# A change to a kernel

A Trainium2 kernel in raw Bass. Each change is traced through the code before it is run; then its result is given, and at the end why.

## The inputs

The reference program's inputs, by name, type and shape:

~~~text
x: float32 [4, 256, 128]
ctx_1024: float32 [4, 256, 128]
mask_BxSxS2_bk1: bool [4, 256, 256]
L0_attn_w_kv_down: float32 [128, 128]
L0_attn_w_kv_up: float32 [128, 2048]
L0_attn_w_q: float32 [128, 1024]
L0_attn_w_out: float32 [1024, 128]
L0_xattn_Wq_c: float32 [128, 128]
L0_xattn_bq_c: float32 [128]
L0_xattn_Wk_s: float32 [128, 128]
L0_xattn_bk_s: float32 [128]
L0_xattn_Wv_s: float32 [128, 128]
L0_xattn_bv_s: float32 [128]
L0_xattn_Wq_s: float32 [128, 128]
L0_xattn_bq_s: float32 [128]
L0_xattn_Wk_c: float32 [128, 128]
L0_xattn_bk_c: float32 [128]
L0_xattn_Wv_c: float32 [128, 128]
L0_xattn_bv_c: float32 [128]
L0_xattn_Wg: float32 [128, 256]
L0_xattn_bg: float32 [128]
L0_ffn_wqkv: float32 [2, 128, 1536]
L0_ffn_q_scale: float32 [2, 64]
L0_ffn_k_scale: float32 [2, 64]
L0_ffn_wo: float32 [2, 512, 128]
L0_ffn_ln_g: float32 [2, 128]
L0_ffn_ln_b: float32 [2, 128]
L0_ffn_w1: float32 [2, 128, 682]
L0_ffn_b1: float32 [2, 682]
L0_ffn_w2: float32 [2, 341, 128]
L0_ffn_b2: float32 [2, 128]
L1_attn_ln_g: float32 [128]
L1_attn_ln_b: float32 [128]
L1_attn_W_in: float32 [512, 128]
L1_attn_conv_w: float32 [256, 4]
L1_attn_conv_b: float32 [256]
L1_attn_W_x: float32 [40, 256]
L1_attn_W_dt: float32 [256, 8]
L1_attn_dt_bias: float32 [256]
L1_attn_A_log: float32 [256, 16]
L1_attn_D: float32 [256]
L1_attn_W_out: float32 [128, 256]
L1_xattn_W_q: float32 [128, 128]
L1_xattn_b_q: float32 [128]
L1_xattn_W_k: float32 [128, 128]
L1_xattn_b_k: float32 [128]
L1_xattn_W_v: float32 [128, 128]
L1_xattn_b_v: float32 [128]
L1_xattn_W_out: float32 [128, 128]
L1_xattn_b_out: float32 [128]
L1_ffn_w1: float32 [512, 128]
L1_ffn_conv_w: float32 [512, 1, 3]
L1_ffn_conv_b: float32 [512]
L1_ffn_w2: float32 [128, 512]
L2_attn_in_proj_weight: float32 [384, 128]
L2_attn_in_proj_bias: float32 [384]
L2_attn_rel_pos_keys: float32 [33, 128]
L2_attn_out_w: float32 [128, 128]
L2_attn_out_b: float32 [128]
L2_xattn_wq: float32 [128, 128]
L2_xattn_bq: float32 [128]
L2_xattn_wk: float32 [128, 128]
L2_xattn_bk: float32 [128]
L2_xattn_wo: float32 [128, 128]
L2_xattn_bo: float32 [128]
L2_ffn_gate_w: float32 [8, 128]
L2_ffn_w_gate: float32 [8, 128, 176]
L2_ffn_w_up: float32 [8, 128, 176]
L2_ffn_w_down: float32 [8, 176, 128]
L2_ffn_sw_gate: float32 [128, 176]
L2_ffn_sw_up: float32 [128, 176]
L2_ffn_sw_down: float32 [176, 128]
L2_ffn_shared_gate_w: float32 [1, 128]
L3_attn_Wq: float32 [128, 128]
L3_attn_Wk: float32 [128, 128]
L3_attn_Wv: float32 [128, 128]
L3_attn_Wo: float32 [128, 128]
L3_attn_slopes: float32 [16]
L3_xattn_Wq: float32 [128, 1024]
L3_xattn_Wk: float32 [128, 1024]
L3_xattn_Wv: float32 [128, 1024]
L3_xattn_Wo: float32 [1024, 128]
L3_xattn_bo: float32 [128]
L3_ffn_shared_up: float32 [512, 128]
L3_ffn_shared_gate: float32 [512, 128]
L3_ffn_shared_down: float32 [128, 512]
L3_ffn_routed_up: float32 [7, 512, 128]
L3_ffn_routed_gate: float32 [7, 512, 128]
L3_ffn_routed_down: float32 [7, 128, 512]
L3_ffn_router_w: float32 [7, 128]
~~~

## The kernel

This version passes the check below. Parts that the changes do not touch are left out, as marked.

~~~python
import numpy as np
import concourse.bass as bass
from concourse import mybir
from contextlib import ExitStack
F32 = mybir.dt.float32
BF16 = mybir.dt.bfloat16
U8 = mybir.dt.uint8
ALU = mybir.AluOpType
ACT = mybir.ActivationFunctionType
AX = mybir.AxisListType
P = 128
B, S = 4, 256
# ... lines 13 to 17 left out
        self.sem, self.before, self.per = sem, before, per
    def at(self, it, k, ahead=0):
        return it * self.per + (self.before + ahead * self.per + k)
# ... lines 21 to 27 left out
        before = self.total[name]
# ... lines 29 to 32 left out
        self.sem, self.totals, self.name = sem, totals, name
        self.before, self.k, self.it, self.loops, self.per = 0, 0, None, 0, 0
# ... lines 35 to 66 left out
        self.PS = ctx.enter_context(nc.psum_tensor("PS", [P, 8, 512], F32))
# ... lines 68 to 139 left out
class Attention:
    H = 16
    def __init__(self, c, D, wq, wk, wv, wo, kv, wlat=None, causal=None, mask=None,
                 bq=None, bk=None, bv=None, bo=None, headmask=None):
        self.c, self.D, self.kv, self.causal, self.mask = c, D, kv, causal, mask
        self.wq, self.wk, self.wv, self.wo, self.wlat = wq, wk, wv, wo, wlat
        self.bq, self.bk, self.bv, self.bo, self.headmask = bq, bk, bv, bo, headmask
        self.hpc = 2 if D == 64 else 4
        self.M = P // self.hpc
        self.NC = self.H // self.hpc
        self.scale = float(D) ** -0.5
        self.qk_jobs = 8 if D == 64 else 1
        self.v_jobs = 4 if D == 64 else 1
        self.NPT = 4 if D == 64 else 8
        self.ybank = 5 if D == 64 else 6
# ... lines 155 to 161 left out
        self.qp_done = s("qp_done", self.qk_jobs)
        self.vp_done = s("vp_done", self.v_jobs)
        self.k_ev = s("k_ev", self.qk_jobs)
        self.q_ev = s("q_ev", self.qk_jobs if D == 64 else self.H)
        self.q_dve = s("q_dve", 8, 1) if D == 8 else None
        self.v_ev = s("v_ev", self.v_jobs)
        self.mask_ready = s("mask_ready", 1) if mask is not None else None
        self.qm_ready = s("qm_ready", 1, 1) if D == 8 else None
# ... lines 170 to 181 left out
        self.XB, self.CB, self.LT = t(0, 256), t(256, 256), t(512, 256)
        self.MB = t(768, 256).bitcast(BF16).rearrange("p (a b) -> p a b", a=2)
        self.QZ = t(1024, 16, 256)
# ... lines 185 to 190 left out
        self.qm, self.qb = t(11376, 16), t(11392, 16)
        if D == 64:
# ... lines 193 to 220 left out
    def tensor(self, pe):
        c, PS = self.c, self.c.PS
        pe.wait_ge(self.x_ready.sem, self.x_ready.at(0, 2))
        src = self.LT if self.wlat is not None else self.XB if self.kv == "x" else self.CB
        def latent(it, d):
            pe.wait_ge(self.src_ready.sem, self.src_ready.at(it, 1, d))
            pe.matmul(PS[:, 4, 0:256], self.wlat, self.XB, start=True, stop=True).then_inc(self.lat_done.sem, 1)
# ... lines 228 to 231 left out
        def queries(it, d, q, bank):
            pe.matmul(PS[:, bank, 0:256], self.wq[:, q * P:(q + 1) * P], self.XB, start=True, stop=True)\
                .then_inc(self.qp_done.sem, 1)
# ... lines 235 to 242 left out
        def scores(it, h, prev):
            if self.D == 64:
                if h % 2 == 0:
                    pe.wait_ge(self.k_ev.sem, self.k_ev.at(it, h // 2 + 1))
                    pe.wait_ge(self.q_ev.sem, self.q_ev.at(it, h // 2 + 1))
                keys = self.KT[:, h // 2, :]
            else:
                if h == 0:
                    pe.wait_ge(self.k_ev.sem, self.k_ev.at(it, 1))
                if prev:
                    pe.wait_ge(self.q_ev.sem, self.q_ev.at(it, h + 1))
                elif h < 8:
                    pe.wait_ge(self.q_ev.sem, self.q_ev.at(0, 2 * h + 2))
                else:
                    pe.wait_ge(self.q_dve.sem, self.q_dve.at(0, h - 7))
# ... lines 258 to 260 left out
            for col, t, n in self.spans():
                masked = self.causal is not None or self.mask is not None
                ins = pe.matmul(PS[:, h % 2, col:col + n], self.QZ[:, h, t * P:(t + 1) * P], keys[:, 0:n],
# ... lines 264 to 279 left out
                for r in range(self.hpc):
                    h = (k * self.hpc + r) % self.H
                    o = PS[r * self.M:(r + 1) * self.M, 6 + k % 2, 0:256]
                    pt = self.PT[:, h % self.NPT, kt * 256:kt * 256 + 256]
                    if self.causal is not None and kt == 1:
                        o, pt = o[:, 128:256], pt[:, 0:128]
                    ins = pe.matmul(o, self.V[:, kt, h * self.M:(h + 1) * self.M], pt,
                                    start=(kt == 0), stop=(kt == 1), skip_group_check=True)
            ins.then_inc(self.o_done.sem, 1)
        def output(it):
            pe.wait_ge(self.o_ev.sem, self.o_ev.at(it, 0))
            for t in range(2):
                for k in range(self.NC):
                    ins = pe.matmul(PS[:, self.ybank, t * P:(t + 1) * P], self.OT[:, k, t * P:(t + 1) * P],
                                    self.wo[:, k, :], start=(k == 0), stop=(k == self.NC - 1))
            ins.then_inc(self.y_done.sem, 1)
        def part(it, prev, cur, nxt):
            for s in range(16):
                if cur:
                    if prev or s >= 2:
                        pe.wait_ge(self.e_done.sem, self.e_done.at(it, s - 1))
                    scores(it, s, prev)
                h = s - 3
                if (h < 0 and prev) or (h >= 0 and cur):
                    if prev or h >= 2:
                        pe.wait_ge(self.pt_ev.sem, self.pt_ev.at(it, h - 1))
                    transposes(it, h)
                k = self.chunk_after(s, 4)
                if k is not None and ((k < 0 and prev) or (k >= 0 and cur)):
                    if self.D == 8 and k == 0 and prev:
                        pe.wait_ge(self.z_ready.sem, self.z_ready.at(it, 0))
                    if self.D == 8 and k == 0:
                        pe.wait_ge(self.v_ev.sem, self.v_ev.at(it, 1))
                    if self.D == 64 and k in (0, 4):
                        pe.wait_ge(self.v_ev.sem, self.v_ev.at(it, 2 if k == 0 else 4))
                    if prev or k >= 2:
                        pe.wait_ge(self.o_ev.sem, self.o_ev.at(it, k - 1))
                    values(it, k)
                if self.D == 64:
                    if cur and s == 4:
                        pe.wait_ge(self.k_ev.sem, self.k_ev.at(it, 8))
                        values_of(it, 0, 2, 4)
                    if cur and s == 5:
                        pe.wait_ge(self.q_ev.sem, self.q_ev.at(it, 8))
                        values_of(it, 0, 3, 5)
                    if prev and s == 6:
                        if cur:
                            pe.wait_ge(self.v_ev.sem, self.v_ev.at(it, 4))
                        output(it)
                    if nxt:
                        if s == 6:
                            pe.wait_ge(self.v_ev.sem, self.v_ev.at(it, 3))
                        if s == 6 and self.wlat is not None:
                            latent(it, 1)
                        q = s - 8
                        if q == 0:
                            pe.wait_ge(self.v_ev.sem, self.v_ev.at(it, 4))
                            pe.wait_ge(self.src_ready.sem, self.src_ready.at(it, 1, 1))
                            if prev:
                                pe.wait_ge(self.z_ready.sem, self.z_ready.at(it, 0))
                        if q >= 0:
                            if q >= 1:
                                pe.wait_ge(self.k_ev.sem, self.k_ev.at(it, q, 1))
                            if q == 5:
                                pe.wait_ge(self.v_ev.sem, self.v_ev.at(it, 1, 1))
                            keys(it, 1, q, 4)
                            if q >= 1:
                                pe.wait_ge(self.q_ev.sem, self.q_ev.at(it, q, 1))
                            if q == 7:
                                pe.wait_ge(self.v_ev.sem, self.v_ev.at(it, 2, 1))
                            queries(it, 1, q, 5)
                        if s == 12:
                            pe.wait_ge(self.k_ev.sem, self.k_ev.at(it, 5, 1))
                            values_of(it, 1, 0, 4)
                        if s == 14:
                            pe.wait_ge(self.q_ev.sem, self.q_ev.at(it, 7, 1))
                            values_of(it, 1, 1, 5)
                else:
                    if prev and s == 5:
                        output(it)
# ... lines 360 to 370 stand in the diff
            latent(0, 0)
        else:
            pe.wait_ge(self.src_ready.sem, self.src_ready.at(0, 1))
        for q in range(self.qk_jobs):
            bank = 4 + 2 * (q % 2)
            if q >= 2:
                pe.wait_ge(self.k_ev.sem, self.k_ev.at(0, q - 1))
            keys(0, 0, q, bank)
            if self.D == 8:
# ... lines 380 to 385 stand in the diff
            values_of(0, 0, 0, 4)
            pe.wait_ge(self.q_ev.sem, self.q_ev.at(0, 7))
            values_of(0, 0, 1, 5)
            pe.wait_ge(self.q_ev.sem, self.q_ev.at(0, 8))
        self.parts(pe, part)
    def scalar(self, a):
        c, PS = self.c, self.c.PS
        a.wait_ge(self.x_ready.sem, self.x_ready.at(0, 2))
        def source(it, d):
            if self.kv == "ctx":
                a.activation(self.CB, c.CT[:, bass.ds(it * S + d * S, S)], ACT.Copy)
            a.activation(self.XB, c.XT[:, bass.ds(it * S + d * S, S)], ACT.Copy).then_inc(self.src_ready.sem, 1)
        def latent(it, d):
            a.wait_ge(self.lat_done.sem, self.lat_done.at(it, 1, d))
            a.activation(self.LT, PS[:, 4, 0:256], ACT.Copy).then_inc(self.lat_ev.sem, 1)
        def keys(it, d, q, bank):
            a.wait_ge(self.kp_done.sem, self.kp_done.at(it, q + 1, d))
            if self.D == 8:
                a.wait_ge(self.vp_done.sem, self.vp_done.at(it, 1, d))
            src = PS[:, bank, 0:256]
            if self.bk is None:
                ins = a.activation(self.KT[:, q, :], src, ACT.Copy)
            else:
                ins = a.activation(self.KT[:, q, :], src, ACT.Identity, bias=self.bk, scale=1.0)
            ins.then_inc(self.k_ev.sem, 1)
        def head_queries(h, inc=1):
            a.activation(self.QZ[:, h, :], PS[:, 5, 0:256], ACT.Identity, bias=self.qb[:, h:h + 1],
                         scale=self.qm[:, h:h + 1]).then_inc(self.q_ev.sem, inc)
        def exps(it, h):
            a.wait_ge(self.mx_done.sem, self.mx_done.at(it, h + 1))
            for col, t, n in self.spans():
                ins = a.activation(self.Pr[:, h % 4, col:col + n], PS[:, h % 2, col:col + n], ACT.Exp,
                                   bias=self.nm[:, h, t:t + 1], scale=1.0, accum_out=self.ss[:, h, t:t + 1])
            ins.then_inc(self.e_done.sem, 1)
        def part(it, prev, cur, nxt):
            for s in range(16):
                if cur:
                    if prev or s >= 4:
                        a.wait_ge(self.t_done.sem, self.t_done.at(it, s - 3))
                    exps(it, s)
                k = self.chunk_after(s, 5)
                if k is not None and ((k < 0 and prev) or (k >= 0 and cur)):
                    a.wait_ge(self.o_done.sem, self.o_done.at(it, k + 1))
                    if k == 0 and prev:
                        a.wait_ge(self.y_done.sem, self.y_done.at(it, 0))
                    a.activation(self.OT[:, k % self.NC, :], PS[:, 6 + k % 2, 0:256], ACT.Copy)\
                        .then_inc(self.o_ev.sem, 1)
                if nxt and self.D == 64:
                    if s == 5:
                        a.wait_ge(self.vp_done.sem, self.vp_done.at(it, 4))
                        source(it, 1)
                    if s == 6 and self.wlat is not None:
                        latent(it, 1)
                    if s >= 8:
                        keys(it, 1, s - 8, 4)
                if nxt and self.D == 8:
                    if s == 0:
                        source(it, 1)
                    if s == 2:
                        a.wait_ge(self.qp_done.sem, self.qp_done.at(it, 1, 1))
                        head_queries(0)
                        head_queries(1)
                    if s >= 2:
                        head_queries(s)
                    if s == 15:
                        keys(it, 1, 0, 4)
        source(0, 0)
        if self.wlat is not None:
            latent(0, 0)
        for q in range(self.qk_jobs):
            keys(0, 0, q, 4 + 2 * (q % 2))
        if self.D == 8:
            a.wait_ge(self.qm_ready.sem, self.qm_ready.at(0, 1))
            a.wait_ge(self.qp_done.sem, self.qp_done.at(0, 1))
            for h in range(8):
                head_queries(h, 2)
        self.parts(a, part)
    def vector(self, v):
        c, PS = self.c, self.c.PS
        v.wait_ge(self.x_ready.sem, self.x_ready.at(0, 2))
        if self.causal is not None:
            v.tensor_copy(c.CMB[:, :], self.causal)
        if self.D == 64:
            v.memset(self.QZ[0:64, 1:16:2, :], 0.0)
            v.memset(self.QZ[64:128, 0:16:2, :], 0.0)
        else:
            c.dve.link(v, v.tensor_scalar(self.qm, self.headmask, self.scale, None, ALU.mult))
# ... lines 473 to 481 stand in the diff
            v.tensor_scalar(self.MB, self.mask[:, bass.ds(it * 2 + 2 * d, 2), :], NEG, None, ALU.mult)\
                .then_inc(self.mask_ready.sem, 1)
        def queries(it, d, q, bank):
            v.wait_ge(self.qp_done.sem, self.qp_done.at(it, q + 1, d))
            src = PS[:, bank, 0:256]
            v.tensor_scalar(self.QZ[0:64, 2 * q, :], src[0:64], self.scale, None, ALU.mult)
            v.tensor_scalar(self.QZ[64:128, 2 * q + 1, :], src[64:128], self.scale, None, ALU.mult)\
                .then_inc(self.q_ev.sem, 1)
        def values_of(it, d, n, bank):
            v.wait_ge(self.vp_done.sem, self.vp_done.at(it, n + 1, d))
            h, t = divmod(n, 2)
            v.tensor_copy(self.V[:, t, h * 512:h * 512 + 512], PS[:, bank, :]).then_inc(self.v_ev.sem, 1)
        def small_values(it):
            v.wait_ge(self.vp_done.sem, self.vp_done.at(it, 1))
            for t in range(2):
                dst = self.V[:, t, 0:512].rearrange("p (h e) -> p h e", e=32)[:, :, 0:8]
                src = PS[:, 4, 256 + t * P:256 + (t + 1) * P].rearrange("p (h e) -> p h e", e=8)
                ins = v.tensor_tensor(dst, src, self.bv.rearrange("p (h e) -> p h e", e=8), ALU.add)
            ins.then_inc(self.v_ev.sem, 1)
        def maxima(it, h):
            v.wait_ge(self.s_done.sem, self.s_done.at(it, h + 1))
            if self.causal is not None:
                v.tensor_reduce(self.nm[:, h, 0:1], PS[:, h % 2, 0:128], AX.X, ALU.max, negate=True)
                ins = v.tensor_reduce(self.nm[:, h, 1:2], PS[:, h % 2, 128:384], AX.X, ALU.max, negate=True)
            else:
                ins = v.tensor_reduce(self.nm[:, h, :], two(PS[:, h % 2, :]), AX.X, ALU.max, negate=True)
            ins.then_inc(self.mx_done.sem, 1)
        def reciprocals(it, h):
            v.wait_ge(self.e_done.sem, self.e_done.at(it, h + 1))
            h %= self.H
            if self.causal is not None:
                v.reciprocal(self.ri[:, h, 0:2], self.ss[:, h, :])
                ins = v.reciprocal(self.ri[:, h, 2:3], self.ss[:, h, 1:2])
            else:
                ins = v.reciprocal(self.ri[:, h, 0:2], self.ss[:, h, :])
            ins.then_inc(self.r_done.sem, 1)
        def spread(it, h):
            v.wait_ge(self.t_done.sem, self.t_done.at(it, h + 1))
            w = self.width()
            v.tensor_copy(self.PT[:, h % self.NPT, 0:w], PS[:, 2 + h % 2, 0:w]).then_inc(self.pt_ev.sem, 1)
        def output(it):
            v.wait_ge(self.y_done.sem, self.y_done.at(it, 0))
            zt = c.Z[:, bass.ds(it * 2 - 2, 2), :]
            xt = c.X[:, bass.ds(it * 2 - 2, 2), :]
            y = two(PS[:, self.ybank, 0:256])
            if self.bo is None:
                v.tensor_tensor(zt, y, xt, ALU.add).then_inc(self.z_ready.sem, 1)
            else:
                c.dve.link(v, v.tensor_tensor(zt, y, xt, ALU.add))
                v.tensor_tensor(zt, zt, self.bo.unsqueeze(1).to_broadcast([P, 2, P]), ALU.add)\
                    .then_inc(self.z_ready.sem, 1)
        def part(it, prev, cur, nxt):
            def live(h):
                return (h < 0 and prev) or (h >= 0 and cur)
            for s in range(16):
                if cur:
                    maxima(it, s)
                if live(s - 1):
                    reciprocals(it, s - 1)
                h = s - 3
                if live(h):
                    if prev or h >= self.NPT:
                        v.wait_ge(self.o_done.sem, self.o_done.at(it, (h - self.NPT) // self.hpc + 1))
                    spread(it, h)
                if self.D == 64:
                    if cur and s in (4, 5):
                        values_of(it, 0, s - 2, s)
                    if prev and s == 6:
                        output(it)
                    if nxt and s >= 8:
                        queries(it, 1, s - 8, 5)
                    if nxt and s in (12, 14):
                        values_of(it, 1, (s - 12) // 2, 4 + (s - 12) // 2)
                    if nxt and s == 15 and self.mask is not None:
                        mask(it, 1)
                else:
                    if cur and s == 4:
                        if prev:
                            v.wait_ge(self.o_done.sem, self.o_done.at(it, 0))
                        small_values(it)
                    if prev and s == 5:
# ... lines 563 to 565 left out
        if self.D == 64:
# ... lines 567 to 618 left out
        c, PS = self.c, self.c.PS
# ... lines 620 to 657 left out
        c, PS = self.c, self.c.PS
# ... lines 659 to 670 left out
        c, PS = self.c, self.c.PS
# ... lines 672 to 786 left out
        c, PS = self.c, self.c.PS
# ... lines 788 to 818 left out
        c, PS = self.c, self.c.PS
# ... lines 820 to 835 left out
        c, PS = self.c, self.c.PS
# ... lines 837 to 887 left out
class TwoWay:
    def __init__(self, c, w, bq, bk, bv, wg, nbg):
# ... lines 890 to 894 left out
        self.q_ev = s("q_ev", 2)
# ... lines 896 to 912 left out
        self.XB, self.CB = t(0, 256), t(256, 256)
# ... lines 914 to 917 left out
        self.G, self.D, self.Y = t(4608, 256), t(4864, 256), t(5120, 256)
        self.nm, self.ss, self.ri = t(5400, 2, 2), t(5404, 2, 2), t(5408, 2, 2)
        self.nb = t(5412, 1)
    def tensor(self, pe):
        c, PS = self.c, self.c.PS
        with pe.Fori(0, B) as it:
            pe.wait_ge(self.src_ready.sem, self.src_ready.at(it, 1))
            for i in range(2):
                qs, ks = (self.XB, self.CB) if i == 0 else (self.CB, self.XB)
# ... lines 927 to 930 left out
            for i in range(2):
                ks = self.CB if i == 0 else self.XB
# ... lines 933 to 936 left out
            for i in range(2):
                pe.wait_ge(self.q_ev.sem, self.q_ev.at(it, i + 1))
# ... lines 939 to 964 left out
    def scalar(self, a):
        c, PS = self.c, self.c.PS
        a.wait_ge(self.x_ready.sem, self.x_ready.at(0, 2))
        with a.Fori(0, B) as it:
            a.activation(self.CB, c.CT[:, bass.ds(it * S, S)], ACT.Copy)
            a.activation(self.XB, c.XT[:, bass.ds(it * S, S)], ACT.Copy).then_inc(self.src_ready.sem, 1)
# ... lines 971 to 986 left out
    def vector(self, v):
        c, PS = self.c, self.c.PS
# ... lines 989 to 992 left out
        with v.Fori(0, B) as it:
            c.dve.enter(it)
            for i in range(2):
                v.wait_ge(self.qk_done.sem, self.qk_done.at(it, 2 * i + 1))
                v.tensor_scalar(self.Q[:, i, :], PS[:, 2 * i, 0:256], self.bq[:, i:i + 1], float(P) ** -0.5,
                                ALU.add, ALU.mult).then_inc(self.q_ev.sem, 1)
# ... lines 999 to 1017 left out
            link(v.tensor_tensor(self.D, self.O[:, 0, :], self.O[:, 1, :], ALU.subtract))
# ... lines 1019 to 1021 left out
            link(v.tensor_tensor(self.D, self.D, self.G, ALU.mult))
            v.tensor_tensor(self.Y, self.D, self.O[:, 1, :], ALU.add).then_inc(self.y_ready.sem, 1)
# ... lines 1024 to 1035 left out
class BandedAttention:
    H = 16
    def __init__(self, c, wq, wk, wv, wo, slopes, rel, band, headmask):
        self.c, self.wq, self.wk, self.wv, self.wo = c, wq, wk, wv, wo
# ... lines 1040 to 1044 left out
        self.q_done, self.q_ev = s("qp_done", 1), s("q_ev", 1)
# ... lines 1046 to 1060 left out
        self.XB, self.KT, self.QB = t(0, 256), t(256, 256), t(512, 256)
        self.QZ = t(768, 16, 256)
# ... lines 1063 to 1070 left out
    def tensor(self, pe):
        c, PS = self.c, self.c.PS
        with pe.Fori(0, B) as it:
            pe.wait_ge(self.src_ready.sem, self.src_ready.at(it, 1))
            pe.matmul(PS[:, 4, 0:256], self.wk, self.XB, start=True, stop=True).then_inc(self.k_done.sem, 1)
            pe.matmul(PS[:, 5, 0:256], self.wq, self.XB, start=True, stop=True).then_inc(self.q_done.sem, 1)
            pe.wait_ge(self.k_ev.sem, self.k_ev.at(it, 1))
            for w, (q0, k0) in enumerate(WINDOWS):
                ins = pe.matmul(PS[:, 4, w * P:(w + 1) * P], self.XB[:, k0:k0 + P], self.wv, start=True, stop=True)
            ins.then_inc(self.v_done.sem, 1)
            def scores(h):
# ... lines 1082 to 1085 left out
                for w, (q0, k0) in enumerate(WINDOWS):
                    ins = pe.matmul(PS[0:WIN_Q, h % 2, w * P:(w + 1) * P], self.QZ[:, h, q0:q0 + WIN_Q],
# ... lines 1088 to 1125 left out
    def scalar(self, a):
        c, PS = self.c, self.c.PS
        a.wait_ge(self.x_ready.sem, self.x_ready.at(0, 2))
        with a.Fori(0, B) as it:
            a.activation(self.XB, c.XT[:, bass.ds(it * S, S)], ACT.Copy).then_inc(self.src_ready.sem, 1)
# ... lines 1131 to 1152 left out
    def vector(self, v):
        c, PS = self.c, self.c.PS
# ... lines 1155 to 1161 left out
        with v.Fori(0, B) as it:
            c.dve.enter(it)
            v.wait_ge(self.q_done.sem, self.q_done.at(it, 1))
            v.tensor_scalar(self.QB, PS[:, 5, 0:256], 8.0 ** -0.5, None, ALU.mult).then_inc(self.q_ev.sem, 1)
# ... lines 1166 to 1198 left out
    def gpsimd(self, g):
        with g.Fori(0, B) as it:
            g.wait_ge(self.q_ev.sem, self.q_ev.at(it, 1))
            for k in range(4):
                g.tensor_tensor(self.QZ[:, 4 * k:4 * k + 4, :], self.QB.unsqueeze(1).to_broadcast([P, 4, 256]),
# ... lines 1204 to 1236 left out
        c, PS = self.c, self.c.PS
# ... lines 1238 to 1256 left out
        c, PS = self.c, self.c.PS
# ... lines 1258 to 1270 left out
        c, PS = self.c, self.c.PS
# ... lines 1272 to 1385 left out
        c, PS = self.c, self.c.PS
# ... lines 1387 to 1442 left out
        c, PS = self.c, self.c.PS
# ... lines 1444 to 1490 left out
        c, PS = self.c, self.c.PS
# ... lines 1492 to 1603 left out
class LocalLayer:
    KEYS = (0, 0, 64, 128)
    HID = (P, P, 85)
    def __init__(self, c, depth, wqkv, qs, ks, wo, lg, lb, w1, b1, w2, w2r, b2, tables, maskb):
# ... lines 1608 to 1664 left out
        self.QZ = t(6472, 8, 256)
# ... lines 1666 to 1684 left out
    def tensor(self, pe):
        c, PS = self.c, self.c.PS
# ... lines 1687 to 1711 left out
        def scores(it, k):
# ... lines 1713 to 1717 left out
            for w in range(4):
                for r in range(2):
                    ins = pe.matmul(PS[64 * r:64 * r + 64, k % 2, w * P:(w + 1) * P],
                                    self.QZ[:, 2 * k + r, w * 64:w * 64 + 64],
# ... lines 1722 to 1823 left out
        c, PS = self.c, self.c.PS
# ... lines 1825 to 1907 left out
    def vector(self, v):
        c, PS = self.c, self.c.PS
# ... lines 1910 to 1916 left out
        v.memset(self.QZ[0:64, 1:8:2, :], 0.0)
        v.memset(self.QZ[64:128, 0:8:2, :], 0.0)
# ... lines 1919 to 1929 left out
        def rotate(it, d, i):
# ... lines 1931 to 1937 left out
            qb = self.QB[:, i % 2, :].rearrange("p (h d) -> p h d", h=8)
# ... lines 1939 to 1941 left out
            v.tensor_tensor(qb[:, :, 0:32], q[:, :, 32:64], tb(64, 96), ALU.mult)
            v.tensor_tensor(qb[:, :, 32:64], q[:, :, 0:32], tb(96, 128), ALU.mult).then_inc(self.ab_done.sem, 1)
# ... lines 1944 to 1961 left out
        def turned(it, d, i):
# ... lines 1963 to 1965 left out
            if j == 0:
                v.tensor_copy(self.QZ[0:64, 0:8:2, t * P:(t + 1) * P], src[0:64])
                ins = v.tensor_copy(self.QZ[64:128, 1:8:2, t * P:(t + 1) * P], src[64:128])
# ... lines 1969 to 2170 left out
    table, at = {}, 0
# ... lines 2172 to 2180 left out
def build(nc, dram, tables, totals, names):
    with ExitStack() as ctx:
# ... lines 2183 to 2214 left out
        makers = {
            "L1a": lambda: Mamba(c, *(W(f"L1a_{n}") for n in ("g", "b", "win", "cw", "cb", "wdti", "wbc", "wdt", "bdt",
                                                             "alog", "D", "wout")), onehot),
# ... lines 2218 to 2336 left out
~~~

## The check

Each version is built for the chip and then run in the instruction-level simulator with its race detector on. The run must end, and the outputs must be finite and agree with the reference within bounds. A version can fail by a data race, a semaphore race, a deadlock, NaN or inf, wrong values, a read of memory that it has not written, or a refusal by the build. The simulator fills memory that was never written with NaN and refuses most reads of bytes that still belong to an earlier tile. The race detector takes semaphore waits and drains, with what follows from them, as order. Queue order serves between TensorE's matmuls and transposes, except in the row-tile case below; on another engine it does not order a compute instruction's write after an earlier compute instruction's read, whatever the distance. It also counts as data races, when nothing orders them, two engines on one PSUM bank and 32-partition quadrant, reads included; two matmuls from different row tiles of one tiling mode into one bank and quadrant; and two Pool instructions in which different Q7 cores both read or both write the same 16 partitions, the cores being counted from each operand's start partition. A wait on an engine's compute instruction covers its earlier compute instructions. Most reads of SBUF or PSUM bytes last written under another tensor's name are refused, padding included.

## Change 1, to the kernel above

~~~diff
--- before.py
+++ after.py
@@ -360,11 +360,11 @@
                     if nxt and s == 1:
                         pe.wait_ge(self.src_ready.sem, self.src_ready.at(it, 1, 1))
                         pe.wait_ge(self.q_ev.sem, self.q_ev.at(it, 16))
-                        if not prev:
-                            pe.wait_ge(self.q_dve.sem, self.q_dve.at(0, 8))
                         queries(it, 1, 0, 5)
                     if nxt and s == 6:
                         pe.wait_ge(self.v_ev.sem, self.v_ev.at(it, 1))
+                        if not prev:
+                            pe.wait_ge(self.q_dve.sem, self.q_dve.at(0, 8))
                         keys(it, 1, 0, 4)
                         small_values()
         if self.wlat is not None:
@@ -380,6 +380,8 @@
                 small_values()
             if q >= 2:
                 pe.wait_ge(self.q_ev.sem, self.q_ev.at(0, q - 1))
+            if self.D == 8:
+                pe.matmul(PS[:, 7, 0:256], self.wq, self.XB, start=True, stop=True)
             queries(0, 0, q, bank + 1)
         if self.D == 64:
             pe.wait_ge(self.k_ev.sem, self.k_ev.at(0, 7))
@@ -473,9 +475,9 @@
             v.tensor_scalar(self.qb, self.qm, self.bq, None, ALU.mult).then_inc(self.qm_ready.sem, 1)
             v.memset(self.V[:, :, :], 0.0)
             v.wait_ge(self.qm_ready.sem, self.qm_ready.at(0, 1))
-            v.wait_ge(self.q_ev.sem, self.q_ev.at(0, 16))
+            v.wait_ge(self.qp_done.sem, self.qp_done.at(0, 1))
             for h in range(8, 16):
-                v.tensor_scalar(self.QZ[:, h, :], PS[:, 5, 0:256], self.qm[:, h:h + 1], self.qb[:, h:h + 1],
+                v.tensor_scalar(self.QZ[:, h, :], PS[:, 7, 0:256], self.qm[:, h:h + 1], self.qb[:, h:h + 1],
                                 ALU.mult, ALU.add).then_inc(self.q_dve.sem, 1)
         c.dve.link(v, v.memset(self.nm[:, :, :], 0.0))
         def mask(it, d):
~~~

### Trace

1. The hunks, in order.
   - Hunk 1 (`tensor`, `part`, D == 8 branch): the wait on `q_dve` at 8, made when `prev` is false, moves from s == 1 (before `queries(it, 1, 0, 5)`, bank 5) to s == 6 (before `keys(it, 1, 0, 4)`, bank 4).
   - Hunk 2 (`tensor`, prologue, D == 8): a new unsignalled matmul of `self.wq` and `self.XB` into `PS[:, 7, 0:256]`, just before `queries(0, 0, q, bank + 1)`.
   - Hunk 3 (`vector`, prologue): the wait on `q_ev` at 16 becomes a wait on `qp_done` at 1, and heads 8 to 15 read bank 7, no longer bank 5.

2. Is the new matmul legal and its data present? For D == 8, `qk_jobs` is 1, so q = 0 and bank = 4. `queries` uses `self.wq[:, 0:128]`. Sixteen heads of 8 make 128 columns, so whole `self.wq` should be the same operand, though its maker is left out. The output is 256 fp32, 1 KiB, inside one 2 KiB bank. `XB` is written by `source(0, 0)`, and PE waits for `src_ready` directly or in `latent`. Start and stop are both true, so the group is closed and stale bits do not count. The operand closes.

3. Does DVE read bank 7 after it is filled? PE order is keys, small values, bank 7 matmul, then the bank 5 matmul with `.then_inc(self.qp_done.sem, 1)`. The Trainium skill's TensorE page states that matmuls start and complete in program order, and the check says that a wait covers earlier instructions. `qp_done.at(0, 1)` is the first count of this layer, from one engine. The next comes from `queries(it, 1, 0, 5)`, so no other increment substitutes for it. That order holds.

4. Do ACT and DVE now collide? ACT's `head_queries` reads `PS[:, 5, 0:256]` for heads 0 to 7; DVE reads bank 7 for heads 8 to 15. The PSUM page makes collisions a matter of bank and quadrant, and the banks differ. They write disjoint heads of `QZ`. `qm` and `qb` are read by both, written before `qm_ready`, for which ACT still waits and DVE still waits too.

5. Is bank 5 overwritten early now that the s == 1 wait is gone? Its only prologue reader is ACT, with eight increments of 2, total 16. PE retains `pe.wait_ge(self.q_ev.sem, self.q_ev.at(it, 16))`. At it = 0 that means all eight reads are over.

6. Can PE overwrite bank 7 while DVE still reads it? `values` uses bank `6 + k % 2`, so bank 7 first comes at k = 1, which needs heads 4 to 7. `chunk_after` is left out, but these heads must be transposed and spread first. Already at s = 2, PE waits for `e_done` at 1; ACT's `exps` for head 0 waited for `mx_done` at 1; DVE's `maxima(0, 0)` stands after the loop over heads 8 to 15. That chain covers all eight reads before s = 2. The DVE prologue comes before its parts, so nothing there depends on the moved wait.

7. Does anything else lose an order that the old DVE wait on `q_ev` gave? `small_values` on DVE at s == 4 reads bank 4, which ACT's `keys` also read. PE's `scores` at h == 0 waits for `k_ev` at 1, and DVE's `maxima` waits for `s_done`, so ACT's read is over. ACT's `source(it, 1)` at s = 0 overwrites `XB`: ACT has waited for `qp_done` at 1, which covers the new matmul's read too.

8. Is `QZ` safe? For heads 8 to 15 `scores` still waits for `q_dve.at(0, h - 7)`, 1 to 8. ACT rewrites `QZ[:, 8, :]` at s = 8, after `exps` waited for `mx_done` at 9; that needs `s_done` at 9, hence PE's read, and covers DVE's first write. Head 15 follows the same chain with 16. Heads 0 and 1 at s = 2 wait for the second `qp_done`, issued after scores 0 and 1.

9. Could the waits form a cycle? DVE's loop needs `qp_done` at 1, which PE gives without needing DVE's loop. At s == 6 `q_dve` already stands at 8 by step 6, so the moved wait passes at once. `keys` writes bank 4 after `v_ev`, with `k_ev` taken at s = 0.

10. Could the previous layer still use bank 7 or the bytes of `QZ`? PE begins with `x_ready.at(0, 2)`, and `src_ready` covers ACT's earlier work. Who raises `x_ready` is left out, so this cannot be settled fully. DVE's `QZ` writes stand behind PE's matmul and its own `x_ready` wait.

11. No fault follows from the printed lines. Values are the same product under the same scale and bias. The riskiest access is DVE's read of bank 7, closed at the front by `qp_done.at(0, 1)` and at the back by the `mx_done` and `e_done` chain. The remaining doubt is bank 7 at the layer's entry. The forecast is a pass.

Verdict before the run: it passes the check (chance of passing: 88 in 100).

### Result

The version passed the check.

## Why change 1 passed

A near version failed with a data race:

~~~text
PsumBankConflict: PSUM bank conflict (core 0): Activation READ(PS) and the earlier DVE READ(PS) both use PSUM bank 5, partitions 0-31, and nothing orders them: the earlier instruction is DVE instruction #1390 and engine Activation is only synchronized with DVE instructions through #1381.
[cut]
~~~

From that version to this one:

~~~diff
--- before.py
+++ after.py
@@ -361,9 +361,9 @@
                         pe.wait_ge(self.src_ready.sem, self.src_ready.at(it, 1, 1))
                         pe.wait_ge(self.q_ev.sem, self.q_ev.at(it, 16))
-                        if not prev:
-                            pe.wait_ge(self.q_dve.sem, self.q_dve.at(0, 8))
                         queries(it, 1, 0, 5)
                     if nxt and s == 6:
                         pe.wait_ge(self.v_ev.sem, self.v_ev.at(it, 1))
+                        if not prev:
+                            pe.wait_ge(self.q_dve.sem, self.q_dve.at(0, 8))
                         keys(it, 1, 0, 4)
                         small_values()
@@ -381,4 +381,6 @@
             if q >= 2:
                 pe.wait_ge(self.q_ev.sem, self.q_ev.at(0, q - 1))
+            if self.D == 8:
+                pe.matmul(PS[:, 7, 0:256], self.wq, self.XB, start=True, stop=True)
             queries(0, 0, q, bank + 1)
         if self.D == 64:
@@ -476,5 +478,5 @@
             v.wait_ge(self.qp_done.sem, self.qp_done.at(0, 1))
             for h in range(8, 16):
-                v.tensor_scalar(self.QZ[:, h, :], PS[:, 5, 0:256], self.qm[:, h:h + 1], self.qb[:, h:h + 1],
+                v.tensor_scalar(self.QZ[:, h, :], PS[:, 7, 0:256], self.qm[:, h:h + 1], self.qb[:, h:h + 1],
                                 ALU.mult, ALU.add).then_inc(self.q_dve.sem, 1)
         c.dve.link(v, v.memset(self.nm[:, :, :], 0.0))
~~~

The weak place is the prologue for D == 8. Both engines build heads from the query product and start on the same signal: ACT's `head_queries` waits for `qp_done` at 1, and so does DVE's loop over heads 8 to 15. Nothing orders the two loops.

The near version had the same DVE wait but read `PS[:, 5, 0:256]`. Its message names an Activation read and DVE read #1390 on bank 5, with ACT synchronized only through #1381. The pair is likely a `head_queries` read and one of DVE's eight `tensor_scalar` reads. In the kernel before the change, `v.wait_ge(self.q_ev.sem, self.q_ev.at(0, 16))` put DVE after all eight ACT reads.

Here DVE reads `PS[:, 7, 0:256]`, filled by the added matmul of `self.wq` and `self.XB`. It precedes the signalled bank 5 matmul, so `qp_done` at 1 covers it: matmuls complete in program order, as the TensorE page states. The PSUM page and the check both decide collisions by bank and quadrant, reads against reads included, so different banks do not collide. Bank 7 is next written by `values` at k = 1, after PE's `e_done` wait, whose chain runs through `mx_done` past DVE's loop.

On a chip. No chip run of this version is shown, and a pass in the simulator leaves that open.

The trace in hindsight. Step 4 decided the case: ACT reads bank 5 and DVE reads bank 7, so the two unordered loops no longer share a bank. Step 3 closed the front of the bank 7 read and step 6 its back. The counts stand on recount: eight ACT increments of 2 make 16, and eight DVE increments make 8.

Step 6 left `chunk_after` open, and step 2 the maker of `wq`. Step 10 left open who raises `x_ready` and who used bank 7 before; the run found no race there. That settles it for the simulator only.

To carry over. When a wait that kept two engines apart on one PSUM bank is loosened so that they run together, check that each reads its own bank (or quadrant), that the signal each waits for covers its fill, and that the new bank's next writer waits for its reader.
